# A change to a kernel

A Trainium2 kernel in raw Bass. Each change is traced through the code before it is run; then its result is given, and at the end why.

## The inputs

From the reference program:

~~~python
kernel_name = 'mk_flamingo_gated_d4_seqx_r8_4550b6'
~~~

The reference program's inputs, by name, type and shape:

~~~text
x: float32 [64, 64, 128]
ctx_1024: float32 [64, 64, 128]
fside_Bx16xSxS2_0: float32 [64, 16, 64, 64]
fside_SxS2_0: float32 [64, 64]
mask_Bx1xSxS2_ik1: int32 [64, 1, 64, 64]
mask_BxS2_bf0: bool [64, 64]
g_xattn: float32 [4]
g_ffn: float32 [4]
L0_xattn_Wq: float32 [128, 128]
L0_xattn_bq: float32 [128]
L0_xattn_Wk: float32 [128, 128]
L0_xattn_bk: float32 [128]
L0_xattn_Wv: float32 [128, 128]
L0_xattn_bv: float32 [128]
L0_xattn_Wo: float32 [128, 128]
L0_xattn_bo: float32 [128]
L0_ffn_Wg: float32 [128, 16]
L0_ffn_w1: float32 [16, 128, 512]
L0_ffn_w2: float32 [16, 512, 128]
L1_xattn_Wq: float32 [128, 128]
L1_xattn_bq: float32 [128]
L1_xattn_Wk: float32 [128, 128]
L1_xattn_bk: float32 [128]
L1_xattn_Wv: float32 [128, 128]
L1_xattn_bv: float32 [128]
L1_xattn_Wo: float32 [128, 128]
L1_xattn_bo: float32 [128]
L1_ffn_W_fc: float32 [512, 128]
L1_ffn_ln_w: float32 [512]
L1_ffn_ln_b: float32 [512]
L1_ffn_W_proj: float32 [128, 512]
L2_xattn_W: float32 [128, 128]
L2_xattn_b: float32 [128]
L2_ffn_gate_w: float32 [128, 8]
L2_ffn_gate_b: float32 [8]
L2_ffn_w1: float32 [8, 128, 512]
L2_ffn_b1: float32 [8, 512]
L2_ffn_w2: float32 [8, 512, 128]
L2_ffn_b2: float32 [8, 128]
L2_ffn_ln_g: float32 [128]
L2_ffn_ln_b: float32 [128]
L3_xattn_Wq: float32 [128, 512]
L3_xattn_Wkv: float32 [128, 1024]
L3_xattn_null_kv: float32 [2, 64]
L3_xattn_ln_q_g: float32 [512]
L3_xattn_ln_q_b: float32 [512]
L3_xattn_ln_out_g: float32 [512]
L3_xattn_ln_out_b: float32 [512]
L3_xattn_Wout: float32 [512, 128]
L3_ffn_Wr: float32 [128, 8]
L3_ffn_W1: float32 [8, 128, 512]
L3_ffn_W3: float32 [8, 128, 512]
L3_ffn_W2: float32 [8, 512, 128]
~~~

## The kernel

This version passes the check below. Parts that the changes do not touch are left out, as marked.

~~~python
from contextlib import ExitStack
import concourse.bass as bass
from concourse import mybir
F32 = mybir.dt.float32
BF16 = mybir.dt.bfloat16
I32 = mybir.dt.int32
U32 = mybir.dt.uint32
U8 = mybir.dt.uint8
ALU = mybir.AluOpType
ACT = mybir.ActivationFunctionType
AX = mybir.AxisListType
P = 128
B, S, D = 64, 64, 128
T = B * S
NT = T // P
# ... lines 16 to 19 left out
CHUNK = 256
MAX_SLOTS = 40 * CHUNK
L2_STRIDE = T + CHUNK
ROW = D + 4
# ... lines 24 to 32 left out
        sb = self.sb
        self.x = sb("x", [P, NT, D])
        self.bn = sb("bn", [P, NT, 6])
        self.mean = sb("mean", [P, NT])
        self.rstd = sb("rstd", [P, NT])
# ... lines 38 to 43 left out
        for layer, slots, top in (("l0", T, 1), ("l2", 8 * L2_STRIDE + CHUNK, 2), ("l3", MAX_SLOTS, 2)):
            self.tables[layer, "in"] = nc.dram_tensor(f"{layer}_rows_in", (slots, ROW), F32).ap()
            self.tables[layer, "out"] = nc.dram_tensor(f"{layer}_rows_out", (top * T, D), F32).ap()
    def sb(self, name, shape, dt=F32):
        return self.ctx.enter_context(self.nc.sbuf_tensor(name, shape, dt))
class Phase:
    def __init__(self, nc, name):
        self.nc, self.name, self.ctx, self.sems = nc, name, ExitStack(), []
# ... lines 52 to 60 left out
    def sb(self, name, shape, dt=F32):
        return self.ctx.enter_context(self.nc.sbuf_tensor(f"{self.name}_{name}", shape, dt, side=self.side))
    def ps(self, name, shape, dt=F32):
        return self.psum.enter_context(self.nc.psum_tensor(f"{self.name}_{name}", shape, dt, side=self.side))
    def sem(self, name):
        self.sems.append(self.nc.alloc_semaphore(f"{self.name}_{name}"))
        return self.sems[-1]
class Part(Phase):
    def __init__(self, phase, name, side):
        self.nc, self.name, self.sems, self.side = phase.nc, name, phase.sems, side
# ... lines 71 to 79 left out
def reused(eng, sem, value):
    if not isinstance(value, int) or value > 0:
        eng.wait_ge(sem, value)
def flat(ap):
    return ap.rearrange("b s d -> (b s) d")
def setup(nc, core, x_dram, ctx_dram, g_xattn, g_ffn):
    G = 4
    with Phase(nc, "setup") as ph:
        g_raw = ph.sb("g_raw", [P, 8])
        raw = ph.sb("raw", [P, 2, G, D])
        turned = [ph.ps(f"turned{k}", [P, G * P]) for k in range(2)]
# ... lines 91 to 137 left out
def statistics(nc, ph, core, name=""):
# ... lines 139 to 145 left out
        V = nc.vector
# ... lines 147 to 151 left out
        V.scalar_tensor_tensor(out=gap[:, :], in0=gap[:, :], scalar=0.25, in1=gap[:, :], op0=ALU.mult, op1=ALU.mult).then_inc(stepped, 1)
# ... lines 153 to 167 left out
        V.scalar_tensor_tensor(out=core.nmr[:, :], in0=core.mean[:, :], scalar=-1.0, in1=core.rstd[:, :], op0=ALU.mult, op1=ALU.mult
                               ).then_inc(nmr_ready, 1)
        dve.wait_ge(nmr_ready, 1)
    return on_vector, nmr_ready
def attention16(nc, core, name, gate, w_dram, b_dram, neg_steps, side=None, fills=(), routing=None):
    G = 4
    HG = H16 // G
    R = P // G
    SIDE = 4
    with Phase(nc, name) as ph:
# ... lines 178 to 181 left out
        which = ph.sb("which", [P, H16])
        own = ph.sb("own", [P, HG])
        xn = ph.sb("xn", [P, 2, D])
# ... lines 185 to 215 left out
        ps_l = ps_t[:, 4:8, :].rearrange("p j k -> p (j k)")
# ... lines 217 to 222 left out
        neg_dma, neg_vector = neg_steps(ph, neg, s["neg_ready"])
# ... lines 224 to 230 left out
        def quad(t):
            return t // 4 if t % 4 == 3 else -1
# ... lines 233 to 259 left out
        def _(pool):
# ... lines 261 to 269 left out
            for h in range(2):
                rows = slice(64 * h, 64 * h + 64)
# ... lines 272 to 310 left out
        def _(pe):
# ... lines 312 to 322 left out
                nc.tensor.transpose(ps_x, xn[:, t % 2, :], core.ident[:, :]).then_inc(s["xnT_ps"], 1)
# ... lines 324 to 337 left out
            def scores(t):
# ... lines 339 to 343 left out
                for g in range(G):
                    rows = slice(R * g, R * g + R)
# ... lines 346 to 402 left out
        def _(act):
# ... lines 404 to 420 left out
            def projected(t, tv):
# ... lines 422 to 428 left out
                if is_tile(tv):
                    reused(act, s["o_ps"], tv - 1)
                    for h in range(2):
                        rows = slice(64 * h, 64 * h + 64)
# ... lines 433 to 440 left out
            def turned(t):
                if not is_tile(t):
                    return
                for k in range(2):
                    act.wait_ge(s["pT_ps"], 2 * t + k + 1)
                    reused(act, s["o_ps"], t)
                    nc.scalar.copy(pT[:, 4 * k:4 * k + 4, :], ps_t[:, 4 * k:4 * k + 4, :]).then_inc(s["pT_ready"], 1)
# ... lines 448 to 551 left out
        self.nc, self.core, self.r, self.out = nc, core, r, out
# ... lines 553 to 589 left out
        core = Core(nc, ctx)
# ... lines 591 to 615 left out
        self.rows_in, self.rows_out = core.tables[layer, "in"], core.tables[layer, "out"]
# ... lines 617 to 619 left out
        self.chunk_base = ph.sb("chunk_base", [1, MAX_SLOTS // CHUNK], I32)
        self.tail = ph.sb("tail", [1, experts], I32)
class Router:
    QUAD = 4
    def __init__(self, nc, ph, core, r, wg_dram, stride, bg_dram=None, cap=None, clamp=None):
        self.nc, self.core, self.r = nc, core, r
        self.wg_dram, self.bg_dram, self.stride, self.cap, self.clamp = wg_dram, bg_dram, stride, cap, clamp
        E, top, Q = r.experts, r.top, self.QUAD
        sb = lambda name, shape, dt=F32: ph.sb(f"rt_{name}", shape, dt)
        self.wg, self.bg = sb("wg", [P, E]), sb("bg", [P, E])
        self.rows = sb("rows", [P, NT, top, ROW])
# ... lines 631 to 633 left out
        self.before, self.ones = sb("before", [P, P]), sb("ones", [P, P])
        self.small = [sb(f"small{k}", [P, Q]) for k in range(6)]
        self.rstd, self.nmr = sb("rstd", [P, NT]), sb("nmr", [P, NT])
# ... lines 637 to 640 left out
        self.best, self.at = sb("best", [P, top, NT]), sb("at", [P, Q])
# ... lines 642 to 703 left out
    def statistics(self, dve, q, summed):
        if not self.is_quad(q):
            return
        V, core, at = self.nc.vector, self.core, self.tiles(q)
        gap, spread, mean, veps, y, yy = (ap[:, :] for ap in self.small)
# ... lines 709 to 714 left out
        V.scalar_tensor_tensor(out=gap, in0=gap, scalar=0.25, in1=gap, op0=ALU.mult, op1=ALU.mult).then_inc(self.s["step"], 1)
# ... lines 716 to 724 left out
        V.scalar_tensor_tensor(out=self.nmr[:, at], in0=mean, scalar=-0.5, in1=self.rstd[:, at], op0=ALU.mult, op1=ALU.mult
                               ).then_inc(self.s["stats_ready"], 1)
# ... lines 727 to 734 left out
        s, at = self.s, self.tiles(q)
# ... lines 736 to 745 left out
        at = self.tiles(q)
# ... lines 747 to 749 left out
    def statistics_on_pool(self, pool, q, summed):
        if not self.is_quad(q):
            return
        s, core, at = self.s, self.core, self.tiles(q)
        gap, spread, mean, veps, half, _ = (ap[:, :] for ap in self.small)
# ... lines 755 to 780 left out
    def normalise(self, act, q):
        if not self.is_quad(q):
            return
        act.wait_ge(self.s["stats_ready"], q + 1)
        top = self.r.top
        for t in range(q * self.QUAD, (q + 1) * self.QUAD):
            self.nc.scalar.activation(self.rows[:, t, :, 0:D], self.core.x[:, t, :].unsqueeze(1).broadcast_to([P, top, D]), ACT.Identity,
                                      scale=self.rstd[:, t:t + 1], bias=self.nmr[:, t:t + 1]).then_inc(self.s["rows_ready"], 1)
    def normalise_tile(self, act, t):
# ... lines 790 to 792 left out
        self.nc.scalar.activation(self.rows[:, t, :, 0:D], self.core.x[:, t, :].unsqueeze(1).broadcast_to([P, self.r.top, D]), ACT.Identity,
                                  scale=self.rstd[:, t:t + 1], bias=self.nmr[:, t:t + 1]).then_inc(self.s["rows_ready"], 1)
    def turn(self, pe, q, ps):
        if not self.is_quad(q):
            return
        pe.wait_ge(self.s["rows_ready"], (q + 1) * self.QUAD)
        reused(pe, self.s["turned_ready"], q)
        for g in range(self.QUAD):
            last = self.nc.tensor.transpose(ps[:, g * P:(g + 1) * P], self.rows[:, q * self.QUAD + g, 0, 0:D], self.core.ident[:, :])
        last.then_inc(self.s["turned_ps"], 1)
    def turned(self, act, q, ps):
        if not self.is_quad(q):
            return
        act.wait_ge(self.s["turned_ps"], q + 1)
        reused(act, self.s["lg_ps"], q)
        self.nc.scalar.copy(self.xT[:, :], ps[:, 0:self.QUAD * P]).then_inc(self.s["turned_ready"], 1)
    def logits(self, pe, q, ps):
        if not self.is_quad(q):
            return
        E = self.r.experts
        pe.wait_ge(self.s["wg_in"], 16 if self.bg_dram is None else 32)
        pe.wait_ge(self.s["turned_ready"], q + 1)
        reused(pe, self.s["lg_read"], q)
        reused(pe, self.s["pos_read"], q)
        for g in range(self.QUAD):
            last = self.nc.tensor.matmul(ps[:, g * E:(g + 1) * E], self.xT[:, g * P:(g + 1) * P], self.wg[:, :], start=True, stop=True)
        last.then_inc(self.s["lg_ps"], 1)
    def read(self, dve, q, ps):
        if not self.is_quad(q):
            return
        V, E, at, s = self.nc.vector, self.r.experts, self.tiles(q), self.s
        dve.wait_ge(s["lg_ps"], q + 1)
        src = ps[:, 0:self.QUAD * E].rearrange("p (t e) -> p t e", e=E)
        lg = self.lg[:, at, :]
        if q == 0:
            dve.wait_ge(s["wg_in"], 16 if self.bg_dram is None else 32)
            dve.wait_ge(s["consts"], 9 if self.cap is None else 10)
        if self.bg_dram is not None:
            read = V.tensor_tensor(lg, src, self.over_tokens(self.bg[:, :]), ALU.add)
        elif self.clamp is not None:
            read = V.tensor_scalar(lg, src, self.clamp, -self.clamp, ALU.min, ALU.max)
        else:
            read = V.tensor_copy(lg, src)
        read.then_inc(s["lg_read"], 1)
    def choose(self, dve, q):
        if not self.is_quad(q):
            return
        V, E, at, s = self.nc.vector, self.r.experts, self.tiles(q), self.s
        lg = self.lg[:, at, :]
        dve.wait_ge(s["lg_read"], q + 1)
        for k in range(self.r.top):
            best, pick = self.best[:, k, at], self.picks[:, q % 2, k, :, :]
            self._step(dve, V.tensor_reduce(best, lg, AX.X, ALU.max))
            self._step(dve, V.tensor_tensor(self.eq[:, :, :], lg, self.over_experts(best), ALU.is_equal))
            self._step(dve, V.tensor_tensor(self.eq[:, :, :], self.eq[:, :, :], self.over_tokens(self.order[:, :]), ALU.mult))
            self._step(dve, V.tensor_reduce(self.at[:, :], self.eq[:, :, :], AX.X, ALU.min))
            reused(dve, s["pos_ps"], q - 1)
            picked = V.tensor_tensor(pick, self.over_tokens(self.order[:, :]), self.over_experts(self.at[:, :]), ALU.is_equal)
            if self.r.top == 1:
                picked.then_inc(s["member_ready"], 1)
            else:
                self._step(dve, picked)
            if k + 1 < self.r.top:
                self._step(dve, V.scalar_tensor_tensor(out=self.lg2[:, :, :], in0=pick, scalar=MASKED, in1=lg, op0=ALU.mult, op1=ALU.add))
                lg = self.lg2[:, :, :]
        if self.r.top > 1:
            reused(dve, s["pos_ps"], q - 1)
            V.tensor_tensor(self.member[:, q % 2, :, :], self.picks[:, q % 2, 0, :, :], self.picks[:, q % 2, 1, :, :], ALU.add).then_inc(s["member_ready"], 1)
    def members(self, q):
        return self.picks[:, q % 2, 0, :, :] if self.r.top == 1 else self.member[:, q % 2, :, :]
    def prefix(self, eng, q):
        if not self.is_quad(q):
            return
        s, Q = self.s, self.QUAD
        eng.wait_ge(s["member_ready"], q + 1)
        reused(eng, s["pos_ps"], q - 1)
        for j in range(Q):
            if j == 0:
                eng.wait_ge(s["running_ready"], Q * q + 1)
            else:
                eng.wait_ge(s["running_ready"], Q * q + j + 1)
            out = self.running[:, q % 2, j + 1, :] if j + 1 < Q else self.running[:, (q + 1) % 2, 0, :]
            if j + 1 == Q:
                reused(eng, s["pos_ps"], q)
            eng.tensor_tensor(out, self.running[:, q % 2, j, :], self.members(q)[:, j, :], ALU.add).then_inc(s["running_ready"], 1)
    def positions(self, pe, q, ps):
        if not self.is_quad(q):
            return
        E, Q, s = self.r.experts, self.QUAD, self.s
        pe.wait_ge(s["consts"], 9 if self.cap is None else 10)
        pe.wait_ge(s["member_ready"], q + 1)
        reused(pe, s["pos_read"], q)
        out = ps[:, 0:Q * E].rearrange("p (t e) -> p t e", e=E)
        self.nc.tensor.matmul(out, self.before[:, :], self.members(q), start=True, stop=False)
        pe.wait_ge(s["running_ready"], Q * q + Q)
        self.nc.tensor.matmul(out, self.ones[:, :], self.running[:, q % 2, 0:Q, :], start=False, stop=True).then_inc(s["pos_ps"], 1)
    def slots(self, dve, q, ps):
        if not self.is_quad(q):
            return
        V, E, Q, at, s, top = self.nc.vector, self.r.experts, self.QUAD, self.tiles(q), self.s, self.r.top
        dve.wait_ge(s["pos_ps"], q + 1)
        pos = ps[:, 0:Q * E].rearrange("p (t e) -> p t e", e=E)
        if self.cap is not None:
            self._step(dve, V.tensor_tensor(self.over[:, :, :], pos, self.over_tokens(self.full[:, :]), ALU.is_ge))
            V.scalar_tensor_tensor(out=self.spot[:, :, :], in0=self.over[:, :, :], scalar=NOWHERE, in1=pos, op0=ALU.mult, op1=ALU.add
                                   ).then_inc(s["pos_read"], 1)
            dve.wait_ge(s["pos_read"], q + 1)
            spot = self.spot[:, :, :]
        else:
            spot = pos
        chosen = V.tensor_tensor(self.chosen[:, :, :, :], self.picks[:, q % 2, :, :, :], spot.unsqueeze(1).broadcast_to([P, top, Q, E]), ALU.mult)
        if self.cap is not None:
            self._step(dve, chosen)
        else:
            chosen.then_inc(s["pos_read"], 1)
            dve.wait_ge(s["pos_read"], q + 1)
        self._step(dve, V.tensor_reduce(self.spot_of[:, :, :], self.chosen[:, :, :, :], AX.X, ALU.add))
        V.tensor_copy(self.r.slot[:, :, at], self.spot_of[:, :, :]).then_inc(s["slots_ready"], 1)
# ... lines 911 to 930 left out
        V, E, NC, s, r = self.nc.vector, self.r.experts, MAX_SLOTS // CHUNK, self.s, self.r
# ... lines 932 to 957 left out
        V.tensor_copy(r.chunk_base[:, :], self.line[0:1, :]).then_inc(s["allotted"], 1)
# ... lines 959 to 967 left out
    def tails_filled(self, sp):
        sp.wait_ge(self.s["tails_filled"], 16 * (self.r.experts + 1))
    def exponents(self, act, temp):
        act.wait_ge(self.s["gap_ready"], 1)
        self.nc.scalar.activation(self.wsum[:, :], self.wsum[:, :], ACT.Exp, scale=1.0 / temp).then_inc(self.s["exp_ready"], 1)
    def differences(self, dve):
        self.nc.vector.tensor_tensor(self.weigh[:, :, :], self.lg[:, :, :], self.best[:, 0, :].unsqueeze(2).broadcast_to([P, NT, self.r.experts]),
                                     ALU.subtract).then_inc(self.s["gap_ready"], 1)
# ... lines 976 to 979 left out
        V = self.nc.vector
# ... lines 981 to 984 left out
    def gaps(self, dve):
        self.nc.vector.tensor_tensor(self.wsum[:, :], self.best[:, 1, :], self.best[:, 0, :], ALU.subtract).then_inc(self.s["gap_ready"], 1)
    def weights(self, dve, sum_eps, gate):
        V, w = self.nc.vector, self.r.weight
        dve.wait_ge(self.s["exp_ready"], 1)
        self._step(dve, V.tensor_scalar(w[:, 0, :], self.wsum[:, :], 1.0, sum_eps, ALU.add, ALU.add))
        self._step(dve, V.reciprocal(w[:, 0, :], w[:, 0, :]))
        if gate is not None:
# ... lines 993 to 999 stand in the diff
    BUFS = 4 if inner == 1 else 2
    STEP = BUFS * inner
    ROWS = 4 if STEP % 4 == 0 else 5
    w1 = ph.sb("w1", [P, BUFS, F])
    w3 = ph.sb("w3", [P, BUFS, F]) if w3_dram is not None else None
    w2 = ph.sb("w2", [P, BUFS, FC, D])
    b1 = ph.sb("b1", [P, BUFS, FC]) if b1_dram is not None else None
    b2 = ph.sb("b2", [P, BUFS, D]) if b2_dram is not None else None
    rows = ph.sb("rows", [P, ROWS, A, ROW])
# ... lines 1009 to 1016 left out
    earlier_sems, reached = earlier if earlier is not None else ({}, {})
    names = "xT_ps xT_ready h_ps h_ready y_ps y_ready target_ready paced".split() + (["s_ready"] if w3 is not None else [])
    names += [f"w_in{k}" for k in range(BUFS)] + [f"rows_in{k}" for k in range(ROWS)] + ["stored0", "stored1"]
    sems = {n: earlier_sems[n] if n in earlier_sems else ph.sem(n) for n in names}
    base = {n: reached.get(n, 0) for n in names}
    def passed(eng, name, value):
        eng.wait_ge(sems[name], value + base[name])
    def freed(eng, name, value):
        if not isinstance(value, int) or value > 0:
            eng.wait_ge(sems[name], value + base[name])
    set_dmas = 2 + (w3 is not None) + (b1 is not None) + (b2 is not None)
    in_tiles = r.rows_in.rearrange("(n a p) d -> n p a d", p=P, a=A)
    w2_tiles = w2_dram.rearrange("e (f p) d -> e p f d", p=P)
    def run(eng, one):
        for c in range(STEP):
            one(0, c)
        with eng.Fori(1, sets // BUFS - 1) as u:
            for c in range(STEP):
                one(u, c)
        for c in range(STEP):
            one(sets // BUFS - 1, c)
    def set_arrived(eng, u, c):
        if c % inner == 0:
# ... lines 1040 to 1045 stand in the diff
                passed(sp, "y_ready", u * STEP + (k + 1 - BUFS) * inner)
            e = u * BUFS + k
            if dynamic:
                at = r.chunk_expert[0:1, e:e + 1] if isinstance(e, int) else r.chunk_expert[0:1, bass.ts(e, 1)]
                e = sp.value_load(at, min_val=0, max_val=r.experts - 1)
            sp.dma_start(w1[:, k, :], w1_dram[e, :, :]).then_inc(sems[f"w_in{k}"], 16)
            if w3 is not None:
                sp.dma_start(w3[:, k, :], w3_dram[e, :, :]).then_inc(sems[f"w_in{k}"], 16)
            if b1 is not None:
                sp.dma_start(b1[:, k, :], b1_dram[e, :, :]).then_inc(sems[f"w_in{k}"], 16)
# ... lines 1056 to 1080 stand in the diff
    def tensor(pe):
        def turn(u, c):
            passed(pe, f"rows_in{c % ROWS}", u * (16 * (STEP // ROWS)) + 16 * (c // ROWS + 1))
            freed(pe, "xT_ready", u * STEP + c)
            for a in range(A):
                last = nc.tensor.transpose(ps_x[:, a * P:(a + 1) * P], rows[:, c % ROWS, a, 0:D], core.ident[:, :])
            last.then_inc(sems["xT_ps"], 1)
        def one(u, c):
            q, k, b = u * STEP + c, c // inner, c % 2
            set_arrived(pe, u, c)
            passed(pe, "xT_ready", q + 1)
            for f in range(FC):
                if w3 is None:
                    freed(pe, "h_ready", (q - 1) * FC + (f + 1))
                    nc.tensor.matmul(ps_h[f][:, 0:CHUNK], w1[:, k, f * P:(f + 1) * P], xT[:, b, :], start=True, stop=True
                                     ).then_inc(sems["h_ps"], 1)
# ... lines 1097 to 1110 left out
            last.then_inc(sems["y_ps"], 1)
        turn(0, 0)
        run(pe, one)
    def scalar(act):
        def one(u, c):
# ... lines 1116 to 1118 left out
            for f in range(FC):
                passed(act, "h_ps", q * FC + (f + 1))
                if w3 is None:
                    if f == 0:
                        freed(act, "y_ps", q - 1)
                    bias = {"bias": b1[:, k, f:f + 1]} if b1 is not None else {}
                    nc.scalar.activation(hT[:, b, f, :], ps_h[f][:, 0:CHUNK], act_func, **bias).then_inc(sems["h_ready"], 1)
# ... lines 1126 to 1132 stand in the diff
            q = u * STEP + c
            passed(dve, "xT_ps", q + 1)
            freed(dve, "h_ps", (q - 1) * FC)
            nc.vector.tensor_copy(xT[:, c % 2, :], ps_x[:, :]).then_inc(sems["xT_ready"], 1)
        def one(u, c):
            q, k, b = u * STEP + c, c // inner, c % 2
            if w3 is not None:
                for f in range(FC):
# ... lines 1141 to 1143 left out
                    nc.vector.tensor_tensor(hT[:, b, f, :], sT[:, f % 2, :], ps_h[2 + f % 2][:, 0:CHUNK], ALU.mult
                                            ).then_inc(sems["h_ready"], 1)
# ... lines 1146 to 1151 left out
            nc.vector.tensor_copy(target[:, b, :], rows[:, c % ROWS, :, D]).then_inc(sems["target_ready"], 1)
# ... lines 1153 to 1185 left out
def experts(nc, core, name, r, sets, inner, w1_dram, w2_dram, act_func, w3_dram=None):
# ... lines 1187 to 1231 left out
class Combine:
    def __init__(self, nc, core, ph, r, norm, gate):
        self.nc, self.core, self.r, self.norm, self.gate = nc, core, r, norm, gate
# ... lines 1235 to 1239 left out
        self.rstd, self.nmr = ph.sb("rstd", [P, NT]), ph.sb("nmr", [P, NT])
# ... lines 1241 to 1255 left out
    def load_rows(self, sp):
        tiles = self.r.rows_out.rearrange("(k n p) d -> k p n d", k=2, p=P)
        for q in range(self.NQ):
            at = slice(4 * q, 4 * q + 4)
            for k in (1, 0):
                sp.dma_start(self.got[:, k, at, :], tiles[k, :, at, :]).then_inc(self.arrived[q], 16)
# ... lines 1262 to 1266 left out
        V, s = self.nc.vector, self.s
# ... lines 1268 to 1273 left out
    def scale(self, act, t):
        if not self.is_tile(t):
            return
        if t % 4 == 0:
            act.wait_ge(self.arrived[t // 4], 32)
        for k in (1, 0):
            self.nc.scalar.activation(self.got[:, k, t, :], self.got[:, k, t, :], ACT.Copy, scale=self.r.weight[:, k, t:t + 1]
                                      ).then_inc(self.s["scaled"], 1)
    def total(self, pool, q):
        if not self.is_quad(q):
            return
        at = slice(4 * q, 4 * q + 4)
        pool.wait_ge(self.s["scaled"], 8 * q + 8)
        pool.tensor_tensor(self.got[:, 0, at, :], self.got[:, 0, at, :], self.got[:, 1, at, :], ALU.add).then_inc(self.s["summed"], 1)
    def row_moments(self, dve, t):
        if not self.is_tile(t):
            return
        dve.wait_ge(self.s["summed"], t // 4 + 1)
        self.nc.vector.bn_stats(self.bn[:, t % 4, :], self.got[:, 0, t, :]).then_inc(self.s["bn_ready"], 1)
    def row_mean(self, dve, t):
        if not self.is_tile(t):
            return
        dve.wait_ge(self.s["bn_ready"], t + 1)
        self.nc.vector.bn_aggr(self.moments[:, t, :], self.bn[:, t % 4, :]).then_inc(self.s["mom_ready"], 1)
    def root(self, pool, q):
        if not self.is_quad(q):
            return
        at, s = slice(4 * q, 4 * q + 4), self.s
        pool.wait_ge(s["mom_ready"], 4 * q + 4)
        pool.wait_ge(s["filled"], 3)
        pool.tensor_scalar(self.veps[:, q % 2, :], self.moments[:, at, 1], LN_EPS, None, ALU.add).then_inc(s["root_steps"], 1)
        pool.tensor_scalar(self.gap[:, q % 2, :], self.moments[:, at, 0], -1.0, None, ALU.mult).then_inc(s["root_steps"], 1)
        pool.wait_ge(s["root_steps"], 4 * q + 2)
        pool.tensor_tensor(self.rstd[:, at], self.veps[:, q % 2, :], self.half[:, :], ALU.pow).then_inc(s["root_steps"], 1)
        pool.wait_ge(s["root_steps"], 4 * q + 3)
        pool.tensor_tensor(self.nmr[:, at], self.gap[:, q % 2, :], self.rstd[:, at], ALU.mult).then_inc(s["root_steps"], 1)
# ... lines 1310 to 1318 left out
        at, s = slice(4 * q, 4 * q + 4), self.s
# ... lines 1320 to 1343 left out
def ternary_ffn(nc, core, name, gate, wfcT_dram, wprojT_dram, ln_w, ln_b):
    F = wfcT_dram.shape[1]
    FC = F // P
    with Phase(nc, name) as ph:
# ... lines 1348 to 1361 left out
        xn = ph.sb("xn", [P, 2, D])
# ... lines 1363 to 1389 left out
        def _(pool):
# ... lines 1391 to 1394 left out
            def root(t, k):
                pool.wait_ge(s["ve_ready"], t + 1)
                reused(pool, s["x_ready"], t - 1)
                pool.tensor_tensor(rs[:, k, :], ve[:, k, :], half[:, :], ALU.pow).then_inc(s["rs_ready"], 1)
# ... lines 1399 to 1425 left out
                nc.tensor.transpose(ps_x[k][:, :], xn[:, k, :], core.ident[:, :]).then_inc(s["xnT_ps"], 1)
# ... lines 1427 to 1476 left out
        def _(dve):
# ... lines 1478 to 1507 left out
            def normalise(t, k):
                reused(dve, s["xnT_ps"], t - 1)
                V.tensor_scalar(xn[:, k, :], core.x[:, t, :], core.mean[:, bass.ts(t, 1)], core.rstd[:, bass.ts(t, 1)],
                                ALU.subtract, ALU.mult).then_inc(s["xn_ready"], 1)
# ... lines 1512 to 1535 left out
def pair_programs(nc, core, ph, gate, wT_dram, b_dram, ctx_dram, pad_dram, r, gate_w, gate_b, temp):
    G = 4
    NSTEP = NT // G
# ... lines 1539 to 1546 left out
    xn = ph.sb("xn", [P, NT, D])
# ... lines 1548 to 1553 left out
    rg = ph.sb("rg", [P, G])
    rgate = ph.sb("rgate", [P, G])
    pT = ph.sb("pT", [P, G * P])
# ... lines 1557 to 1563 stand in the diff
    def is_step(c):
        return 0 <= c < NSTEP
    def sync(sp):
        sp.dma_start(wT[:, :], wT_dram).then_inc(s["w_in"], 16)
        sp.dma_start(b[:, :], b_dram.rearrange("(r a) -> r a", a=1)).then_inc(s["w_in"], 16)
        src = pad_dram.rearrange("(a b) k -> a (b k)", a=1)
        sp.dma_start(pad[:, :, :, :].rearrange("p b n k -> p (b n k)"), src.broadcast_to([P, NT * P])).then_inc(s["pad_in"], 16)
# ... lines 1571 to 1576 left out
    def gpsimd(pool):
        pool.memset(across[:, :], 0.0).then_inc(s["across_ready"], 1)
        pool.wait_ge(s["across_ready"], 1)
        for k in range(2):
# ... lines 1581 to 1587 stand in the diff
                router.prepare(pool)
        for t in range(NT):
            router.scatter_tile(pool, t)
    def tensor(pe):
        pe.wait_ge(s["w_in"], 32)
        def project_context(c):
            if not is_step(c):
                return
            reused(pe, s["yp_ready"], c)
            nc.tensor.matmul(ps_c[:, :], wT[:, :], core.ctxT[:, c * G * P:(c + 1) * G * P], start=True, stop=True).then_inc(s["c_ps"], 1)
# ... lines 1598 to 1604 stand in the diff
            last.then_inc(s["xnT_ps"], 1)
        def project(c):
            if not is_step(c):
                return
            pe.wait_ge(s["xnT_ready"], c + 1)
            reused(pe, s["xp_ready"], c)
            nc.tensor.matmul(ps_p[:, :], wT[:, :], xnT[:, :], start=True, stop=True).then_inc(s["p_ps"], 1)
        def scores(c):
            if not is_step(c):
                return
            pe.wait_ge(s["yp_ready"], c + 1)
# ... lines 1616 to 1629 left out
        def values(c):
            if not is_step(c):
                return
            pe.wait_ge(cx_in[c * CX // NSTEP], 16)
            pe.wait_ge(s["pT_ready"], c + 1)
            reused(pe, s["x_ready"], c * G)
            for g in range(G):
# ... lines 1637 to 1652 stand in the diff
        act.wait_ge(s["w_in"], 32)
        def turned_x(c):
            if not is_step(c):
                return
            act.wait_ge(s["xnT_ps"], c + 1)
            reused(act, s["p_ps"], c)
            nc.scalar.copy(xnT[:, :], ps_x[:, :]).then_inc(s["xnT_ready"], 1)
        def projected(c):
            if not is_step(c):
                return
            act.wait_ge(s["p_ps"], c + 1)
            reused(act, s["s_ps"], c - 1)
            nc.scalar.activation(xp[:, c % 2, :], ps_p[:, :], ACT.Relu, bias=b[:, :]).then_inc(s["xp_ready"], 1)
        def context(c):
            if not is_step(c):
                return
            act.wait_ge(s["c_ps"], c + 1)
            reused(act, s["s_ps"], c - 1)
            nc.scalar.activation(yp[:, c % 2, :], ps_c[:, :], ACT.Relu, bias=b[:, :]).then_inc(s["yp_ready"], 1)
# ... lines 1672 to 1680 left out
        def turned(c):
            if not is_step(c):
                return
# ... lines 1684 to 1701 stand in the diff
            for k in range(2):
                V.scalar_tensor_tensor(out=neg[:, :, k * S:(k + 1) * S], in0=pad[:, k, :, :], scalar=MASKED,
                                       in1=across[:, k * S:(k + 1) * S].unsqueeze(1).broadcast_to([P, NT, S]),
                                       op0=ALU.mult, op1=ALU.add).then_inc(s["neg_ready"], 1)
            dve.wait_ge(s["neg_ready"], 2)
# ... lines 1707 to 1715 left out
        def residual(c):
# ... lines 1717 to 1719 left out
            V.reciprocal(rg[:, :], den[:, c % 2, :]).then_inc(s["den_gate"], 1)
# ... lines 1721 to 1726 left out
                V.scalar_tensor_tensor(out=core.x[:, t, :], in0=ps_o[:, g * P:(g + 1) * P], scalar=rgate[:, g:g + 1],
                                       in1=core.x[:, t, :], op0=ALU.mult, op1=ALU.add).then_inc(s["x_ready"], 1)
            for g in range(G):
# ... lines 1730 to 1749 stand in the diff
        pe.wait_ge(s["yp_ready"], NSTEP)
        pe.wait_ge(s["xnT_ready"], NSTEP)
        pe.wait_ge(s["xp_ready"], NSTEP)
        pe.wait_ge(s["sum_max"], 2 * NSTEP)
        pe.wait_ge(s["pT_ready"], NSTEP)
        pe.wait_ge(s["x_ready"], NT)
        pe.wait_ge(router.s["turned_ready"], NT // 4)
        pe.wait_ge(router.s["allotted"], 1)
# ... lines 1758 to 1763 stand in the diff
    H = 8
    I = H * HD
    J = I // P
    E1 = HD + 1
    AHEAD = 4
# ... lines 1769 to 1775 stand in the diff
    wqT = ph.sb("wqT", [P, J, P])
    wqq = ph.sb("wqq", [P, P])
    wqg = ph.sb("wqg", [P, I])
    wkv = ph.sb("wkv", [P, 2 * I])
    wout = ph.sb("wout", [P, J, D])
    w_log = ph.sb("w_log", [P, J, D])
    w_out = ph.sb("w_out", [P, J, D])
    lq = ph.sb("lq", [P, 2, I])
    log = ph.sb("log", [P, J])
# ... lines 1785 to 1795 left out
    root = ph.sb("root", [P, NT + AHEAD, 2])
    qb = ph.sb("qb", [P, 2, H, HD])
    nmq = ph.sb("nmq", [P, H])
    qc = ph.sb("qc", [P, H, HD])
    pq = ph.sb("pq", [P, I])
    nmk0 = ph.sb("nmk0", [P, H])
    nmk = ph.sb("nmk", [P, H])
    kc = ph.sb("kc", [P, I])
    ek = ph.sb("ek", [P, I + H])
# ... lines 1805 to 1812 stand in the diff
    o1 = ph.sb("o1", [P, 2, I])
    bo = ph.sb("bo", [P, 6])
    mo = ph.sb("mo", [P, NT, 2])
    oT = ph.sb("oT", [P, I])
    ps_q, ps_kv, ps_t = (ph.ps(n, [P, I]) for n in ("ps_q", "ps_kv", "ps_t"))
    ps_cm = ph.ps("ps_cm", [P, 2, 512])
# ... lines 1819 to 1823 left out
    s = {n: ph.sem(n) for n in (
# ... lines 1825 to 1831 left out
    turned = {n: k + 1 for k, n in enumerate("shift_ps wq_total wqT_ps colsum_ps wqq_ps".split())}
    W_DMAS = 11
    router = Router(nc, ph, core, r, wr_dram, cap, cap=cap, clamp=1e4)
    ps_l = ps_ym[:, 2 * D:2 * D + 64]
    def quad(t):
        return t // 4 if t % 4 == 3 else -1
# ... lines 1838 to 1859 left out
    def gpsimd(pool):
        pool.memset(half[:, :], -0.5).then_inc(s["filled"], 1)
        pool.memset(ones[:, :], 1.0).then_inc(s["filled"], 1)
        pool.memset(v[:, :, HD:E1], 1.0).then_inc(s["filled"], 1)
        pool.wait_ge(s["w_in"], 16 * W_DMAS)
# ... lines 1865 to 1867 left out
        def roots(t):
# ... lines 1869 to 1875 left out
            pool.tensor_tensor(root[:, t + AHEAD, own], var[:, t + AHEAD, own], half[:, own], ALU.pow).then_inc(s["roots_ready"], 1)
        def key_norm(t):
            if not is_tile(t):
# ... lines 1879 to 1885 stand in the diff
                return
            pool.wait_ge(s["mq_ready"], t + 1)
            reused(pool, s["pq_ready"], t)
            pool.tensor_tensor(qc[:, :, :], qb[:, t % 2, :, :], nmq[:, :].unsqueeze(2).broadcast_to([P, H, HD]), ALU.add
                               ).then_inc(s["qc_ready"], 1)
        def null_values(t):
# ... lines 1892 to 1896 left out
            pool.tensor_tensor(nvt[:, :, :, :], en.unsqueeze(3).broadcast_to([P, 2, J, E1]),
                               nv[:, :].unsqueeze(1).unsqueeze(1).broadcast_to([P, 2, J, E1]), ALU.mult).then_inc(s["nvt_ready"], 1)
        def shifted(t):
            if not is_tile(t):
                return
            pool.wait_ge(s["xnT_ps"], t + 1)
            pool.wait_ge(s["qsq_ready"], t + 1)
            pool.wait_ge(before.s["xbn_ready"], t + 1)
# ... lines 1905 to 1908 left out
        for i in range(FIRST, NT + 9):
            query_centred(i + 2)
            key_norm(key_tile(i) - 2)
            router.prefix(pool, quad(i - 5))
            router.scatter_tile(pool, i - 9)
            roots(i)
            before.update(pool, quad(i + 9))
# ... lines 1916 to 1923 stand in the diff
        for j in range(J):
            last = nc.tensor.matmul(ps_ym[:, 0:D], lob[:, j:j + 1].broadcast_to([P, P]), wout[:, j, :], start=(j == 0), stop=(j == J - 1))
        last.then_inc(s["weights_ps"], 1)
# ... lines 1927 to 1930 left out
        for j in range(J):
# ... lines 1932 to 1950 left out
            nc.tensor.transpose(ps_x, core.x[:, t, :], core.ident[:, :]).then_inc(s["xnT_ps"], 1)
# ... lines 1952 to 2022 left out
        def outputs(t):
# ... lines 2024 to 2028 left out
            for j in range(J):
                for h in range(2):
                    for b in range(2):
                        rows = slice(64 * h, 64 * h + 64)
# ... lines 2033 to 2078 left out
    def scalar(act):
# ... lines 2080 to 2127 left out
        def output_variance(t):
# ... lines 2129 to 2131 left out
            nc.scalar.activation(var[:, t + AHEAD, 1:2], mo[:, t, 1:2], ACT.Identity, bias=before.eps_once[:, :]).then_inc(s["vo_ready"], 1)
        act.wait_ge(before.s["filled"], 3)
# ... lines 2134 to 2137 left out
        for i in range(FIRST, NT + 9):
# ... lines 2139 to 2141 left out
            before.normal(act, i + 9)
            turned_outputs(i - 1)
            key_exponents(k)
            turned_queries(i + 1)
            values(k)
# ... lines 2147 to 2153 stand in the diff
    def vector(dve):
        V = nc.vector
        dve.wait_ge(s["w_in"], 16 * W_DMAS)
# ... lines 2157 to 2159 left out
        V.tensor_tensor(w_log[:, :, :], wout[:, :, :], log[:, :].unsqueeze(2).broadcast_to([P, J, D]), ALU.mult).then_inc(s["weights_made"], 1)
# ... lines 2161 to 2163 left out
        V.memset(nv[:, HD:E1], 1.0).then_inc(s["weights_made"], 1)
        dve.wait_ge(s["weights_made"], made["wq_mean"])
        V.tensor_scalar(wqc[:, :], wq[:, :], wqm[:, 1:2], None, ALU.subtract).then_inc(s["weights_made"], 1)
        V.tensor_scalar(nv[:, 0:HD], nv[:, 0:HD], 8.0, None, ALU.mult).then_inc(s["weights_made"], 1)
        dve.wait_ge(s["weights_ps"], turned["shift_ps"])
        V.tensor_copy(shift[:, :], ps_ym[:, 0:D]).then_inc(s["weights_made"], 1)
        dve.wait_ge(s["weights_made"], made["wq_centred"])
        dve.wait_ge(s["weights_ps"], turned["wq_total"])
        V.scalar_tensor_tensor(out=wqg[:, :], in0=ps_q[:, :], scalar=-1.0 / D, in1=wqc[:, :], op0=ALU.mult, op1=ALU.add).then_inc(s["weights_made"], 1)
# ... lines 2173 to 2177 left out
        V.scalar_tensor_tensor(out=w_out[:, :, :], in0=ps_kv[:, 0:D].unsqueeze(1).broadcast_to([P, J, D]), scalar=-1.0 / I, in1=w_log[:, :, :],
                               op0=ALU.mult, op1=ALU.add).then_inc(s["weights_made"], 1)
# ... lines 2180 to 2187 left out
        def key_centred(t):
# ... lines 2189 to 2195 left out
            V.tensor_tensor(kc[:, :].rearrange("p (c k) -> p c k", k=S), ps_kv[:, :].rearrange("p (c k) -> p c k", k=S),
                            nmk[:, :].unsqueeze(2).broadcast_to([P, H, S]), ALU.add).then_inc(s["kc_ready"], 1)
# ... lines 2198 to 2203 left out
        def query_variance(t):
# ... lines 2205 to 2207 left out
            dve.wait_ge(before.s["eps_ready"], t + 1)
            V.tensor_scalar(var[:, t, 0:1], qsq[:, t:t + 1], 0.0, before.eps[:, t:t + 1], ALU.max, ALU.add).then_inc(s["ve_ready"], 1)
        def combined(t):
            if not is_tile(t):
# ... lines 2212 to 2225 stand in the diff
            dve.wait_ge(s["q_ps"], t + 1)
            dve.wait_ge(s["roots_ready"], t + 1)
            reused(dve, s["qc_ready"], t - 1)
            V.scalar_tensor_tensor(out=qb[:, t % 2, :, :].rearrange("p h d -> p (h d)"), in0=ps_q[:, :], scalar=root[:, t, 0:1],
# ... lines 2230 to 2236 left out
        def query_denominators(t):
# ... lines 2238 to 2240 left out
            V.reciprocal(rq[:, :, :], o_view[:, :, :, HD]).then_inc(s["rq_ready"], 1)
# ... lines 2242 to 2276 left out
        for i in range(FIRST, NT + 9):
# ... lines 2278 to 2283 left out
            key_maximum(k)
            output_moments(i)
            key_centred(k)
# ... lines 2287 to 2296 stand in the diff
            before.x_mean_of(dve, i + 5)
            summed(i - 1)
            router.choose(dve, quad(i - 4))
            router.aggregate(dve, i - 1, s["summed"])
            router.offsets(dve, quad(i - 2))
        router.gaps(dve)
        router.weights(dve, 1e-12, route_gate)
    def psum_free(pe):
        for name in ("xnT_ready", "qsq_ready", "qb_ready", "kc_ready", "v_ready", "cmb_ready", "kS_ready", "qT_ready", "oT_ready", "o1_ready", "x_ready"):
# ... lines 2306 to 2310 left out
def pairs_to_end(nc, core, a, r2, r3, out):
    with Phase(nc, "l23") as phase:
        small = Part(phase, "l2c", "left")
        combine = Combine(nc, core, small, r2, (a["L2_ffn_ln_g"], a["L2_ffn_ln_b"]), 6)
        before = Part(phase, "l2a", "left")
        pairs, rows_in, pairs_psum_free, pairs_done, allotted = pair_programs(
            nc, core, before, 2, a["L2_xattn_W"], a["L2_xattn_b"], a["ctx_1024"], a["mask_BxS2_bf0"], r2, a["L2_ffn_gate_w"], a["L2_ffn_gate_b"], 0.9)
# ... lines 2318 to 2324 stand in the diff
        arrivals = Part(phase, "l2c", "right")
        combine.allocate_rows(arrivals)
        own = Part(phase, "l3a", "left")
# ... lines 2328 to 2339 left out
        def _(sp):
            combine.load_gains(sp)
            pairs.sync(sp)
            sp.wait_ge(allotted, 1)
# ... lines 2344 to 2387 left out
def build_rest(nc, core, a, out, stop):
    def neg_of_side(ph, neg, ready):
# ... lines 2390 to 2393 left out
        def dma(sp):
            for b in range(2):
                rows = slice(64 * b, 64 * b + 64)
# ... lines 2397 to 2456 left out
~~~

## The check

Each version is built for the chip and then run in the instruction-level simulator with its race detector on. The run must end, and the outputs must be finite and agree with the reference within bounds. A version can fail by a data race, a semaphore race, a deadlock, NaN or inf, wrong values, a read of memory that it has not written, or a refusal by the build. The simulator fills memory that was never written with NaN and refuses most reads of bytes that still belong to an earlier tile.

## Change 1, to the kernel above

~~~diff
--- before.py
+++ after.py
@@ -993,7 +993,7 @@
             self._step(dve, V.tensor_scalar(w[:, 0, :], w[:, 0, :], self.core.gates[:, gate:gate + 1], None, ALU.mult))
         V.tensor_tensor(w[:, 1, :], self.wsum[:, :], w[:, 0, :], ALU.mult).then_inc(self.s["weighed"], 1)
         dve.wait_ge(self.s["weighed"], 1)
-def expert_programs(nc, core, ph, r, sets, inner, w1_dram, w2_dram, act_func, w3_dram=None, b1_dram=None, b2_dram=None, dynamic=False, earlier=None):
+def expert_programs(nc, core, ph, r, sets, inner, w1_dram, w2_dram, act_func, w3_dram=None, b1_dram=None, b2_dram=None, dynamic=False, earlier=None, rows_by_scalar=None):
     F = w1_dram.shape[2]
     FC = F // P
     A = CHUNK // P
@@ -1040,6 +1040,16 @@
             passed(eng, f"w_in{c // inner}", (u + 1) * (16 * set_dmas))
     def is_last(u, c):
         return isinstance(u, int) and u == sets // BUFS - 1 and c == STEP - 1
+    def load_rows(eng, u, c):
+        q = u * STEP + c
+        if dynamic:
+            at = r.chunk_base[0:1, q:q + 1] if isinstance(q, int) else r.chunk_base[0:1, bass.ts(q, 1)]
+            first = eng.value_load(at, min_val=0, max_val=r.rows_in.shape[0] - CHUNK)
+            tile = r.rows_in[bass.ds(first, CHUNK), :].rearrange("(a p) d -> p a d", p=P)
+        else:
+            tile = in_tiles[q, :, :, :]
+        freed(eng, "target_ready", q - ROWS + 1)
+        eng.dma_start(rows[:, c % ROWS, :, :], tile).then_inc(sems[f"rows_in{c % ROWS}"], 16)
     def sync(sp, rows_ready=None, behind_first=None):
         def load_set(u, k):
             if not isinstance(u, int) or u > 0:
@@ -1056,25 +1066,17 @@
             if b2 is not None:
                 sp.dma_start(b2[:, k, :], b2_dram[e, :, :].broadcast_to([P, D])).then_inc(sems[f"w_in{k}"], 16)
             sp.dma_start(w2[:, k, :, :], w2_tiles[e, :, :, :]).then_inc(sems[f"w_in{k}"], 16)
-        def load_rows(u, c):
-            q = u * STEP + c
-            if dynamic:
-                at = r.chunk_base[0:1, q:q + 1] if isinstance(q, int) else r.chunk_base[0:1, bass.ts(q, 1)]
-                first = sp.value_load(at, min_val=0, max_val=r.rows_in.shape[0] - CHUNK)
-                tile = r.rows_in[bass.ds(first, CHUNK), :].rearrange("(a p) d -> p a d", p=P)
-            else:
-                tile = in_tiles[q, :, :, :]
-            freed(sp, "target_ready", q - ROWS + 1)
-            sp.dma_start(rows[:, c % ROWS, :, :], tile).then_inc(sems[f"rows_in{c % ROWS}"], 16)
         def one(u, c):
             ahead = rows_ready is not None and isinstance(u, int) and u == 0
             if ahead and c == 0:
                 for k in range(BUFS):
                     load_set(u, k)
-                rows_ready(sp)
+                if rows_by_scalar is None:
+                    rows_ready(sp)
             if not ahead and c % inner == 0:
                 load_set(u, c // inner)
-            load_rows(u, c)
+            if rows_by_scalar is None:
+                load_rows(sp, u, c)
             if ahead and c == STEP - 1 and behind_first is not None:
                 behind_first(sp)
         run(sp, one)
@@ -1126,7 +1128,13 @@
                 else:
                     freed(act, "h_ready", q * FC + (f - 1))
                     nc.scalar.activation(sT[:, f % 2, :], ps_h[f % 2][:, 0:CHUNK], act_func).then_inc(sems["s_ready"], 1)
+            if rows_by_scalar is not None and not (isinstance(u, int) and u == sets // BUFS - 1 and c + ROWS - 1 >= STEP):
+                load_rows(act, *((u, c + ROWS - 1) if c + ROWS - 1 < STEP else (u + 1, c + ROWS - 1 - STEP)))
         nc.scalar.preload_act_table(act_func)
+        if rows_by_scalar is not None:
+            rows_by_scalar(act)
+            for c in range(ROWS - 1):
+                load_rows(act, 0, c)
         run(act, one)
     def vector(dve):
         def copy_x(u, c):
@@ -1557,7 +1565,7 @@
     ps_c, ps_x, ps_p, ps_s, ps_t, ps_o = (ph.ps(n, [P, G * P]) for n in ("ps_c", "ps_x", "ps_p", "ps_s", "ps_t", "ps_o"))
     ps_r, ps_l = ph.ps("ps_r", [P, G * P]), ph.ps("ps_l", [P, 512])
     router = Router(nc, ph, core, r, gate_w, L2_STRIDE, bg_dram=gate_b)
-    s = {n: ph.sem(n) for n in ("w_in pad_in across_ready neg_ready c_ps yp_ready xn_ready xnT_ps xnT_ready p_ps "
+    s = {n: ph.sem(n) for n in ("w_in pad_in across_ready neg_ready c_ps yp_ready first_ready xn_ready xnT_ps xnT_ready p_ps "
                                 "xp_ready s_ps sum_max p_ready pT_ps pT_ready o_ps den_gate x_ready summed").split()}
     cx_in = [ph.sem(f"cx_in{k}") for k in range(CX)]
     root_on_vector, nmr_ready = statistics(nc, ph, core)
@@ -1581,7 +1589,7 @@
             pool.memset(across[64 * k:64 * k + 64, 64 * (1 - k):64 * (1 - k) + 64], MASKED).then_inc(s["across_ready"], 1)
         pool.wait_ge(s["across_ready"], 3)
         pool.wait_ge(nmr_ready, 1)
-        for t in range(NT):
+        for t in range(G, NT):
             pool.tensor_scalar(xn[:, t, :], core.x[:, t, :], core.mean[:, t:t + 1], core.rstd[:, t:t + 1],
                                ALU.subtract, ALU.mult).then_inc(s["xn_ready"], 1)
             if t == 2 * G - 1:
@@ -1598,7 +1606,10 @@
         def turn_x(c):
             if not is_step(c):
                 return
-            pe.wait_ge(s["xn_ready"], c * G + G)
+            if c == 0:
+                pe.wait_ge(s["first_ready"], G)
+            else:
+                pe.wait_ge(s["xn_ready"], c * G)
             reused(pe, s["xnT_ready"], c)
             for g in range(G):
                 last = nc.tensor.transpose(ps_x[:, g * P:(g + 1) * P], xn[:, c * G + g, :], core.ident[:, :])
@@ -1637,16 +1648,16 @@
                 at = slice(g * P, (g + 1) * P)
                 last = nc.tensor.matmul(ps_o[:, at], pT[:, at], cx[:, c * G + g, :], start=True, stop=True)
             last.then_inc(s["o_ps"], 1)
-        for i in range(-3, NSTEP + 2):
+        for i in range(-3, NSTEP + 3):
             scores(i + 1)
             project_context(i + 3)
-            router.positions(pe, i - 2, ps_l[:, 256:512])
+            router.positions(pe, i - 3, ps_l[:, 256:512])
             turn_p(i)
             turn_x(i + 2)
             values(i)
             project(i + 2)
-            router.logits(pe, i - 1, ps_l)
-            router.turn(pe, i, ps_r)
+            router.logits(pe, i - 2, ps_l)
+            router.turn(pe, i - 1, ps_r)
         router.totals(pe, ps_l[:, 256:512])
     def scalar(act):
         nc.scalar.preload_act_table(ACT.Exp)
@@ -1684,18 +1695,21 @@
             act.wait_ge(s["pT_ps"], c + 1)
             reused(act, s["o_ps"], c)
             nc.scalar.copy(pT[:, :], ps_t[:, :]).then_inc(s["pT_ready"], 1)
-        for i in range(-3, NSTEP + 2):
+        for i in range(-3, NSTEP + 3):
             turned(i)
             turned_x(i + 2)
             exponent(i + 1)
             projected(i + 2)
+            router.normalise(act, i - 1)
             context(i + 3)
-            router.normalise(act, i)
-            router.turned(act, i, ps_r)
+            router.turned(act, i - 1, ps_r)
         router.exponents(act, temp)
     def vector(dve):
         V = nc.vector
         root_on_vector(dve)
+        for t in range(G):
+            V.tensor_scalar(xn[:, t, :], core.x[:, t, :], core.mean[:, t:t + 1], core.rstd[:, t:t + 1], ALU.subtract, ALU.mult
+                            ).then_inc(s["first_ready"], 1)
         def masks():
             dve.wait_ge(s["pad_in"], 16)
             dve.wait_ge(s["across_ready"], 3)
@@ -1730,20 +1744,21 @@
                 t = c * G + g
                 dve.wait_ge(s["x_ready"], t + 1)
                 V.bn_stats(core.bn[:, t, :], core.x[:, t, :]).then_inc(s["summed"], 1)
-        for i in range(-3, NSTEP + 2):
+        for i in range(-3, NSTEP + 3):
             softmax(i + 1)
             if i == -2:
                 masks()
-            router.slots(dve, i - 2, ps_l[:, 256:512])
+            router.slots(dve, i - 3, ps_l[:, 256:512])
             residual(i)
             router.statistics(dve, i, s["summed"])
-            router.read(dve, i - 1, ps_l)
-            router.choose(dve, i - 1)
-            router.prefix(dve, i - 1)
+            router.read(dve, i - 2, ps_l)
+            router.choose(dve, i - 2)
+            router.prefix(dve, i - 2)
         router.gaps(dve)
         router.allot(dve, ps_l[:, 256:512])
         router.weights(dve, 0.0, None)
     def rows_sent(sp):
+        sp.wait_ge(router.s["allotted"], 1)
         router.scattered(sp)
         router.tails_filled(sp)
     def psum_free(pe):
@@ -1758,6 +1773,7 @@
     def done(eng):
         eng.wait_ge(router.s["weighed"], 1)
         router.scattered(eng)
+        router.tails_filled(eng)
     return Programs(sync, tensor, scalar, vector, gpsimd), rows_sent, psum_free, done, router.s["allotted"]
 def linear_programs(nc, core, ph, before, gate, wq_dram, wkv_dram, null_kv, lnq_g, lnq_b, lno_g, lno_b, wout_dram, r, wr_dram, cap, route_gate):
     HD = 64
@@ -1769,7 +1785,7 @@
     LEAD = KEY_LEAD
     EARLY = KEY_EARLY
     RING = LEAD + 2
-    FIRST = -17
+    FIRST = -20
     wq = ph.sb("wq", [P, I])
     wqm = ph.sb("wqm", [P, 2])
     wqc = ph.sb("wqc", [P, I])
@@ -1805,8 +1821,8 @@
     kS = ph.sb("kS", [P, I])
     v = ph.sb("v", [P, H, E1])
     nvt = ph.sb("nvt", [P, 2, J, E1])
-    cmb = ph.sb("cmb", [P, 2, J, E1])
-    rk = ph.sb("rk", [P, 2, J])
+    cmb = ph.sb("cmb", [P, 2, 2, J, E1])
+    rk = ph.sb("rk", [P, 2, 2, J])
     cms = ph.sb("cms", [P, RING, 2, J, E1])
     qT = ph.sb("qT", [P, J, 2, S])
     rq = ph.sb("rq", [P, 2, J])
@@ -1879,7 +1895,7 @@
                 return
             pool.wait_ge(s["rk_ready"], t + 1)
             reused(pool, s["o_ps"], t - RING + 1)
-            pool.tensor_tensor(cms[:, t % RING, :, :, :], cmb[:, :, :, :], rk[:, :, :].unsqueeze(3).broadcast_to([P, 2, J, E1]), ALU.mult
+            pool.tensor_tensor(cms[:, t % RING, :, :, :], cmb[:, t % 2, :, :, :], rk[:, t % 2, :, :].unsqueeze(3).broadcast_to([P, 2, J, E1]), ALU.mult
                                ).then_inc(s["cms_ready"], 1)
         def query_centred(t):
             if not is_tile(t):
@@ -1916,8 +1932,8 @@
             shifted(i + 3)
             null_values(key_tile(i))
             router.roots_on_pool(pool, quad(i - 1))
-            before.root(pool, quad(i + 13))
-            before.total(pool, quad(i + 17))
+            before.root(pool, quad(i + 14))
+            before.total(pool, quad(i + 20))
     def tensor(pe):
         pe.wait_ge(s["w_in"], 16 * W_DMAS)
         pe.wait_ge(s["weights_made"], made["wout_gated"])
@@ -2147,7 +2163,7 @@
             turned_x(i + 5)
             output_variance(i)
             before.x_eps_of(act, i + 5)
-            before.scale(act, i + 17)
+            before.scale(act, i + 20)
             router.turned(act, quad(i - 3), ps_t)
             router.normalise(act, quad(i - 2))
         router.exponents(act, 1.0)
@@ -2212,14 +2228,14 @@
                 return
             dve.wait_ge(s["cm_ps"], t + 1)
             dve.wait_ge(s["nvt_ready"], t + 1)
-            reused(dve, s["cms_ready"], t)
-            V.tensor_tensor(cmb[:, :, :, :].rearrange("p b j e -> p b (j e)"), ps_cm[:, :, 0:J * E1],
+            reused(dve, s["cms_ready"], t - 1)
+            V.tensor_tensor(cmb[:, t % 2, :, :, :].rearrange("p b j e -> p b (j e)"), ps_cm[:, :, 0:J * E1],
                             nvt[:, :, :, :].rearrange("p b j e -> p b (j e)"), ALU.add).then_inc(s["cmb_ready"], 1)
         def key_denominators(t):
             if not is_tile(t):
                 return
             dve.wait_ge(s["cmb_ready"], t + 1)
-            V.reciprocal(rk[:, :, :], cmb[:, :, :, HD]).then_inc(s["rk_ready"], 1)
+            V.reciprocal(rk[:, t % 2, :, :], cmb[:, t % 2, :, :, HD]).then_inc(s["rk_ready"], 1)
         def query_offset(t):
             if not is_tile(t):
                 return
@@ -2287,10 +2303,10 @@
             output_mean(i)
             query_offset(i + 3)
             combined(k - 1)
-            before.row_moments(dve, i + 13)
+            before.row_moments(dve, i + 14)
             residual(i - 1)
             before.x_moments_of(dve, i + 5)
-            before.row_mean(dve, i + 13)
+            before.row_mean(dve, i + 14)
             router.read(dve, quad(i - 4), ps_l)
             router.slots(dve, quad(i - 5), ps_l)
             key_denominators(k - 1)
@@ -2318,7 +2334,7 @@
         before.release_psum()
         part = Part(phase, "l2e", "right")
         expert, all_stored, psum_free, used = expert_programs(nc, core, part, r2, MAX_SLOTS // CHUNK, 1, a["L2_ffn_w1"], a["L2_ffn_w2"], ACT.Gelu,
-                                                        b1_dram=a["L2_ffn_b1"], b2_dram=a["L2_ffn_b2"], dynamic=True)
+                                                        b1_dram=a["L2_ffn_b1"], b2_dram=a["L2_ffn_b2"], dynamic=True, rows_by_scalar=rows_in)
         part.release_psum()
         part.release()
         before.release()
~~~

### Trace

1. Hunks in order.
   - `expert_programs` gains `rows_by_scalar`. `load_rows` moves out of `sync` and takes an engine. It touches the `rows` ring, `rows_in{k}`, `target_ready` and `chunk_base`.
   - `sync` skips `rows_ready` and the row loads when the scalar queue does them. `scalar` waits, loads ROWS-1 chunks, then one per step.
   - `pair_programs`: new `first_ready`. Tiles 0..3 of `xn` move to Vector, and the wait in `turn_x` changes.
   - The pair loops run to NSTEP+3, and router stages fall one step later on PE, Activation and Vector. `normalise` moves before `context`.
   - `rows_sent` gains an `allotted` wait; `done` gains `tails_filled`.
   - Linear: FIRST -17 to -20. `cmb` and `rk` are doubled with index `t % 2`, and the wait in `combined` is loosened.
   - `scale`/`total` go to i+20; `row_moments`/`row_mean`/`root` go to i+14.
   - The call passes `rows_by_scalar=rows_in`.

2. Are all 40 chunks loaded once? Here inner=1, so BUFS=4, STEP=4, ROWS=4, sets=40. The prologue loads q=0,1,2. Step (0,0) loads (0,3)=3; (0,1) loads (1,0)=4; (0,3) loads 6. Middle, u=5, c=2: (6,1)=25, and the current q is 22, so q+3. The Fori covers u=1..8; (8,3) loads (9,2)=38. In the last block, c=0 has c+3=3, which is not >=4, so it loads 39; c=1..3 skip. Slots are c%4, matching PE's `rows_in{c % ROWS}`, one +16 per u. The counts agree.

3. Can a load overwrite live rows? At step q, chunk q+3 enters the slot of q-1, behind `freed(eng, "target_ready", q - ROWS + 1)`, which for q+3 is target_ready>=q. That is the Vector copy of chunk q-1's column D. Vector had also waited `xT_ps` for q-1, incremented by the last PE transpose, and matmuls complete in order. Both readers are finished. Each slot has one DMA in flight on its own semaphore, as the Trainium skill's DMA page asks. Closed.

4. Can Activation block itself on that wait? It comes after all h activations of q. Vector's step q-1 needs PE step q-1, h_ready of q-1, and at most rows q or q+1, which were issued at steps q-3 and q-2. Inside `load_set`, SP's weight loads wait only on `y_ready`. No cycle appears in the printed waits.

5. Who orders `chunk_base` and DRAM rows for the new queue? `rows_by_scalar(act)` runs before the first load: `allotted`>=1 covers the `tensor_copy` into `chunk_base`, then `scattered` and `tails_filled` cover the DRAM writes. SP still reads `chunk_expert`, behind the printed `sp.wait_ge(allotted, 1)`. Activation's earlier work, `exponents`, precedes these waits, so the gap/exp/weights chain is served. Activation is a legal plain-DMA issuer.

6. SP lost `rows_ready`. Can `behind_first` now overwrite pair buffers early? The lost waits were `scattered` and `tails_filled`. `done` has `weighed`, `scattered` and now `tails_filled`, which is the same set. `behind_first`'s body is left out, so its call of `done` is not shown. The removed row loads had no positive `target_ready` wait in the first block (q-3<=0), so no other order was lost there. Later, combine rows reuse the right side only after stores, which follow every row consumption; that call site is also left out.

7. First `xn` tiles. `root_on_vector` ends in `dve.wait_ge(nmr_ready, 1)`, after mean and rstd, so the four `tensor_scalar` inputs are complete. PE step 0 waits first_ready>=4. Step 1 needs tiles 4..7, which are Pool increments 1..4, and it waits c*G=4. Step 7 waits 28, and Pool emits 28 in total. `if t == 2 * G - 1` is t=7, still inside `range(G, NT)`, so `prepare` runs. Closed.

8. Router shift: does each stage reach q=7? NSTEP=8, i ends at 10: positions/slots i-3=7; logits/read/choose i-2 reach 7 at i=9; turn/normalise i-1 reach 7 at i=8. Complete.

9. Waits in step i of that loop. PE `positions(i-3)` needs member i-2 and running_ready 4q+4, made by Vector in step i-1. `logits(i-2)` needs `turned_ready` i-1 (Activation step i-1) and pos_read>=i-2, which is slots(i-3) on Vector this step. That follows softmax(i+1), whose scores PE issued earlier in the step. `turn(i-1)` needs normalise(i-1), placed after `projected(i+2)`, whose p_ps PE issued before `turn`. Router `turned(i-1)` wants lg_ps>=i-1, and logits(i-2) is before turn(i-1). `prefix(i-2)` at j=3 wants pos_ps>=i-2, given by positions(i-3), early in the same PE step. No cycle.

10. Could the earlier `normalise` starve `context`? It needs statistics(i-1), Vector step i-1, which depends on values(i-1) and turned(i-1) of the preceding step. scores(c) uses context(c) from step c-3 and runs at PE step c-1. There is slack, so this closes.

11. The shared bank `ps_l`: logits in the low half, positions in 256:512. positions(q) waits member_ready q+1, later than Vector's read(q); logits(q) waits pos_read q, after slots(q-1). Accesses by PE and Vector stay ordered. `picks[q%2]`: slots(q-2) ran on Vector a step before choose(q), with completion waited by `pos_read`. Holds.

12. Double `cmb`. combined(t) writes half t%2 behind cms_ready>=t-1, meaning key_norm(t-2) is done, the former reader of that half and of `rk[t%2]`. t=0 and 1 need no wait; t=2 waits 1; t=31 waits 30. key_norm(t) waits rk_ready t+1 and reads t%2 in both. The shapes [P,2,J,E1], [P,2,J] and the flattened 260 columns match. Growth is 2080+32 bytes; the total cannot be formed.

13. Combine leads. total(q) runs at i=4q-17, together with scale(4q+3). row_moments(4q) is at i=4q-14, after it. root(q) and row_mean(4q+3) are both at 4q-11. normal(4q) is at 4q-9, update(q) at 4q-6. Tile 0 scales at i=-20=FIRST, so none is skipped. `got` is printed with slices `4 * q` to `4 * q + 4` or by t, and `moments` by t, so the longer lead wraps nothing there. Distances between row_moments, row_mean and the four-slot `bn` are unchanged. quad(-25+...) gives negative quads, rejected by the guards.

14. `first_ready` adds one semaphore; the total is not formable from the print.

15. Weighing: no printed line breaks order, counts or shapes. The riskiest new access is Activation's DMA into the `rows` ring with an address from `chunk_base`. It is closed by `rows_by_scalar(act)` and `freed(eng, "target_ready", q - ROWS + 1)`. The residual risk is left-out `behind_first` code that may have leaned on SP's old wait. The forecast is a pass.

Verdict before the run: it passes the check (chance of passing: 80 in 100).

### Result

The version passed the check. It also gave the right result on a Trainium2 chip.

## Why change 1 passed

A near version failed with a data race:

~~~text
RaceCondition: Single-core race (core 0)
READ(l2f_chunk_base) without proper synchronization with prior op WRITE(l2f_chunk_base) which is DVE instruction #1416, but this READ is only synchronized with DVE instructions through #1396.
Prior Instruction I-20373 : DVE TensorCopy wait:S[l2a_rt_step]>=243 out=[dt.int32@l2f_chunk_base_set:[[40, 1], [1, 40]]] in=[dt.float32@l2a_rt_line_set:[[40, 1], [1, 40]]]  update:S[l2a_rt_allotted]++1
Current Instruction I-17458 : ACT TensorLoad wait:S[l2a_rt_tails_filled]>=144 out=[R[Activation_tmp_load_l2f_chunk_base_17457]] in=[dt.int32@l2f_chunk_base_set:[[40, 1], [1, 1]]] 
~~~

From that version to this one:

~~~diff
--- before.py
+++ after.py
@@ -1759,4 +1759,5 @@
         router.weights(dve, 0.0, None)
     def rows_sent(sp):
+        sp.wait_ge(router.s["allotted"], 1)
         router.scattered(sp)
         router.tails_filled(sp)
@@ -1773,4 +1774,5 @@
         eng.wait_ge(router.s["weighed"], 1)
         router.scattered(eng)
+        router.tails_filled(eng)
     return Programs(sync, tensor, scalar, vector, gpsimd), rows_sent, psum_free, done, router.s["allotted"]
 def linear_programs(nc, core, ph, before, gate, wq_dram, wkv_dram, null_kv, lnq_g, lnq_b, lno_g, lno_b, wout_dram, r, wr_dram, cap, route_gate):
~~~

The riskiest change is moving the row loads from SP to the Activation queue. `load_rows(act, 0, c)` starts with `value_load` of `r.chunk_base`, which Vector writes at the end of `allot` with `V.tensor_copy(r.chunk_base[:, :], self.line[0:1, :]).then_inc(s["allotted"], 1)`. In the kernel before the change SP made this read, and `sp.wait_ge(allotted, 1)` in `pairs_to_end` protected it. A wait on SP's queue does not hold back Activation.

Here `rows_by_scalar(act)` is `rows_in`, that is `rows_sent`, and its first line `sp.wait_ge(router.s["allotted"], 1)` now runs on Activation ahead of the first load.

The near version lacks that line. Its message names the pair: DVE TensorCopy I-20373 into `l2f_chunk_base`, and ACT TensorLoad I-17458 reading it. Activation had waited for `l2a_rt_tails_filled` >= 144, which is 16 * (8 + 1), yet that orders it only behind DVE instruction #1396, while the write is #1416. The tail fills therefore depend on earlier Vector work and say nothing about the later copy.

The deciding rule comes from the message and the code: a reader on another engine needs a wait that covers the write itself. The Trainium skill's overview agrees that engines run in parallel and meet only through semaphores. The near version on a chip: not run.

The trace in hindsight. The forecast was right. Step 5 decided it: "`allotted`>=1 covers the `tensor_copy` into `chunk_base`" is the very order whose absence the near version's message reports. The recounts hold: the last rows load is chunk 39, `turn_x` waits for 28 at its last step, `positions` and `slots` reach 7 at i=10, `cmb` and `rk` grow by 2080 and 32 bytes, and tile 0 is scaled at i=-20. Step 6 rested on the left-out body of `behind_first` and a left-out call site, and step 5's placing of `exponents` before the waits on unprinted assembly. The pass raises no fault there in the simulator, and the chip run gave the right result.

To carry over. When a load that takes its address from an on-chip table moves to another engine's queue, check that a wait on the new queue covers the table's last write. A wait left on the old queue, or one on work that began before that write, does not cover it.
